# A change to a kernel

A Trainium2 kernel in Tile for eight cores. Each change is traced through the code before it is run; then its result is given, and at the end why.

## The inputs

From the reference program:

~~~python
kernel_name = 'mk_vit_tower_cls_d1_tok_img768_r4_cfebbf'
~~~

The reference program's inputs, by name, type and shape, before any split over the cores:

~~~text
x: bfloat16 [64, 3, 96, 96]
cls_tok: bfloat16 [1, 1, 192]
L0_tok_W: bfloat16 [192, 768]
L0_tok_b: bfloat16 [192]
L0_attn_W_Q: bfloat16 [12, 192, 64]
L0_attn_b_Q: bfloat16 [12, 64]
L0_attn_W_K: bfloat16 [12, 192, 64]
L0_attn_b_K: bfloat16 [12, 64]
L0_attn_W_V: bfloat16 [12, 192, 64]
L0_attn_b_V: bfloat16 [12, 64]
L0_attn_W_O: bfloat16 [12, 64, 192]
L0_attn_b_O: bfloat16 [192]
L0_ffn_gate_w: bfloat16 [192, 8]
L0_ffn_gate_b: bfloat16 [8]
L0_ffn_w1: bfloat16 [8, 192, 768]
L0_ffn_b1: bfloat16 [8, 768]
L0_ffn_w2: bfloat16 [8, 768, 192]
L0_ffn_b2: bfloat16 [8, 192]
~~~

## The kernel

This version passes the check below.

~~~python
import numpy as np
import ml_dtypes
import concourse.bass as bass
import concourse.tile as tile
from concourse import mybir
from concourse.libnrt import PhysicalAddress, logical_to_physical_core_id
from concourse.kernels.custom_comms.operand import get_peer_info
F32 = mybir.dt.float32
BF16 = mybir.dt.bfloat16
ACT = mybir.ActivationFunctionType
ALU = mybir.AluOpType
AX = mybir.AxisListType
ET = mybir.EngineType
NB = 8
S = 37
NT = NB * S
HT = NT // 2
M = HT // 2
D = 192
DP = 96
NH = 12
HP = 6
FF = 768
NE = 8
EPS = 1e-5
def input_shard_spec():
    return {"x": (("core_a", "core_b", "hbm"), None, None, None)}
C_ID, C_NID, C_MASK, C_TRI, C_W = 0, 128, 256, 320, 360
R_INC, R_IOTA, R_SEL, R_W = 0, M, M + 64, M + 64 + 512
CAP = 64
def _constants():
    c = np.zeros((128, C_W), np.float32)
    c[:, C_ID:C_ID + 128] = np.eye(128)
    c[:, C_NID:C_NID + 128] = -np.eye(128)
    for h in range(2):
        for q in range(S):
            r = 64 * h + q
            c[r, C_MASK + q] = -800.0
            c[r, C_TRI:C_TRI + S] = 1000.0 * (np.arange(S) > q)
    return c.astype(ml_dtypes.bfloat16)
def _route_constants():
    c = np.zeros((128, R_W), np.float32)
    c[:, R_INC:R_INC + M] = np.arange(128)[:, None] <= np.arange(M)[None, :]
    c[:, R_IOTA:R_IOTA + CAP] = 1 + np.arange(CAP)
    for g in range(4):
        for h in range(2):
            c[8 + 2 * g + h, R_SEL + 128 * g + 64 * h:R_SEL + 128 * g + 64 * h + 64] = 1.0
    return c.astype(ml_dtypes.bfloat16)
def _indicator():
    c = np.zeros((2, NB, S), np.float32)
    c[0, :, 1:] = 1.0
    c[1, :, 0] = 1.0
    return c.reshape(2, NT).astype(ml_dtypes.bfloat16)
def kernel(tc, ins, outs):
    nc = tc.nc
    ins = {k: v[tuple(slice(None) for _ in v.shape)] for k, v in ins.items()}
    out = outs[0][:, :, :]
    consts = nc.inline_tensor(_constants())
    rconsts = nc.inline_tensor(_route_constants())
    slotno = nc.inline_tensor((1.0 + np.arange(128) % CAP).astype(np.float32).reshape(128, 1))
    indic = nc.inline_tensor(_indicator())
    nc.scalar.preload_act_table_set("natural_log_exp_and_others")
    with tc.sbuf_pool(name="w", bufs=1) as wp, tc.sbuf_pool(name="t", bufs=3) as tp, tc.sbuf_pool(name="g", bufs=16) as gp, \
            tc.psum_pool(name="ps", bufs=4) as pp, tc.psum_pool(name="ps2", bufs=2) as pp2:
        def ps(shape, dt=F32):
            return pp.tile(shape, dt, name="bank")
        warm = wp.tile([128, 512], BF16, name="warm")
        nc.vector.memset(warm[:], 0.0)
        eps = wp.tile([128, 1], F32, name="eps")
        nc.vector.memset(eps[:], EPS)
        half = wp.tile([128, 2], F32, name="half")
        nc.gpsimd.memset(half[:], -0.5)
        ones = wp.tile([128, 128], BF16, name="ones")
        nc.gpsimd.memset(ones[:], 1.0)
        xr = [wp.tile([72, 16, 6, 16], BF16, name=f"x0{q}") for q in range(2)]
        def load_pixels(q):
            nc.sync.dma_start(out=xr[q][:].rearrange("p k j w -> p (k j w)"),
                              in_=ins["x"][4 * q:4 * q + 4].rearrange("b c (i k) w -> (b c i) (k w)", k=16))
        cst = wp.tile([128, C_W], BF16, name="cst")
        ident = cst[:, C_ID:C_ID + 128]
        wt = [wp.tile([128, FF], BF16, name="wt0"), wp.tile([64, FF], BF16, name="wt1")]
        ind = wp.tile([128, NT], BF16, name="ind")
        tb = wp.tile([128, D], BF16, name="tb")
        nc.vector.memset(tb[:], 0.0)
        nc.vector.memset(ind[:], 0.0)
        load_pixels(0)
        nc.scalar.dma_start(out=cst[:], in_=consts[:, :])
        nc.sync.dma_start(out=wt[0][:], in_=ins["L0_tok_W"][0:128, :])
        nc.scalar.dma_start(out=wt[1][:], in_=ins["L0_tok_W"][128:192, :])
        nc.sync.dma_start(out=tb[0:1], in_=ins["L0_tok_b"].rearrange("(a d) -> a d", a=1))
        nc.scalar.dma_start(out=tb[1:2], in_=ins["cls_tok"][0])
        nc.scalar.dma_start(out=ind[0:2, :], in_=indic[:, :])
        load_pixels(1)
        wqkv = []
        for nm in ("Q", "K", "V"):
            w = wp.tile([DP + 1, NH, 2, 64], BF16, name="w" + nm)
            nc.sync.dma_start(out=w[0:DP].rearrange("p h j e -> p h (j e)"),
                              in_=ins["L0_attn_W_" + nm].rearrange("h (p j) e -> p h (j e)", j=2))
            nc.gpsimd.dma_start(out=w[DP:DP + 1, :, 0, :], in_=ins["L0_attn_b_" + nm].rearrange("(a h) e -> a h e", a=1))
            wqkv.append(w)
        bO = wp.tile([128, D], BF16, name="bO")
        nc.gpsimd.dma_start(out=bO[:], in_=ins["L0_attn_b_O"].rearrange("(a d) -> a d", a=1).broadcast_to([128, D]))
        wO = wp.tile([128, HP, D], BF16, name="wO")
        nc.sync.dma_start(out=wO[:], in_=ins["L0_attn_W_O"].rearrange("(g h) e d -> (h e) g d", h=2))
        gw = wp.tile([DP + 1, 2, NE], BF16, name="gw")
        nc.gpsimd.dma_start(out=gw[0:DP], in_=ins["L0_ffn_gate_w"].rearrange("(p j) e -> p j e", j=2))
        nc.gpsimd.dma_start(out=gw[DP:DP + 1, 0, :], in_=ins["L0_ffn_gate_b"].rearrange("(a e) -> a e", a=1))
        b2 = wp.tile([128, D], BF16, name="b2")
        nc.gpsimd.memset(b2[:], 0.0)
        nc.gpsimd.dma_start(out=b2[0:NE, :], in_=ins["L0_ffn_b2"])
        w1 = wp.tile([DP + 1, NE, 2, FF], BF16, name="w1")
        w2 = wp.tile([128, NE, 6, D], BF16, name="w2")
        nc.gpsimd.dma_start(out=w1[DP:DP + 1, :, 0, :], in_=ins["L0_ffn_b1"].rearrange("(a e) h -> a e h", a=1))
        rc = wp.tile([128, R_W], BF16, name="rc")
        nc.sync.dma_start(out=rc[:], in_=rconsts[:, :])
        slot = wp.tile([128, 1], F32, name="slot")
        nc.gpsimd.dma_start(out=slot[:], in_=slotno[:, :])
        for e in range(NE):
            nc.sync.dma_start(out=w1[0:DP, e], in_=ins["L0_ffn_w1"][e].rearrange("(p j) h -> p j h", j=2))
            nc.sync.dma_start(out=w2[:, e], in_=ins["L0_ffn_w2"][e].rearrange("(k p) d -> p k d", p=128))
        XT = wp.tile([128, 2, 3, NB, S], BF16, name="XT")
        nc.vector.memset(XT[:, :, :, :, 0:1], 0.0)
        xT = wp.tile([DP + 1, 2, NT + 32], BF16, name="xT")
        nc.gpsimd.memset(xT[:, :, NT:NT + 32], 0.0)
        nc.gpsimd.memset(xT[DP:DP + 1, 0, 0:NT], 1.0)
        Xe = [wp.tile([DP + 1, 2, NE * CAP], BF16, name=f"Xe{q}") for q in range(2)]
        for t in Xe:
            nc.gpsimd.memset(t[DP:DP + 1, 0, :], 1.0)
        uT = wp.tile([DP + 1, 2, NT], BF16, name="uT")
        nc.gpsimd.memset(uT[DP:DP + 1, 0, :], 1.0)
        Ps = [wp.tile([128, HP, 2, 64], BF16, name=f"P{i}") for i in range(2)]
        for P in Ps:
            nc.gpsimd.memset(P[:], 0.0)
        tie = wp.tile([128, 2, NE], F32, name="tie")
        for e in range(NE):
            nc.gpsimd.memset(tie[:, :, e:e + 1], -1e-6 * e)
        gpad = [wp.tile([128, 2, 128], BF16, name=f"gpad{i}") for i in range(2)]
        for g in gpad:
            nc.gpsimd.memset(g[:], 0.0)
        pw = ps([128, 512])
        for _ in range(7):
            nc.tensor.matmul(pw[:], lhsT=warm[:, 0:128], rhs=warm[:], start=True, stop=True, skip_group_check=True)
        wT = wp.tile([128, 6, D], BF16, name="wT")
        def weights_T(k):
            p = ps([128, 2, D], BF16)
            for kk in range(2):
                for i, (h0, hn) in enumerate([(0, 128), (128, 64)]):
                    nc.tensor.transpose(p[:, kk, h0:h0 + hn], wt[i][:, 128 * (k + kk):128 * (k + kk) + 128], ident[0:hn, 0:hn])
            nc.scalar.copy(out=wT[:, k:k + 2, :], in_=p[:])
        def pixels(q):
            x1 = wp.tile([72, 6, 16, 16], BF16, name=f"x1{q}")
            nc.vector.tensor_copy(out=x1[:].rearrange("p j k w -> p k j w"), in_=xr[q][:])
            x1v = x1[:].rearrange("p j k w -> p j (k w)")
            for hf in range(2):
                p = ps([128, 6, 4, 3, 6], BF16)
                for j in range(6):
                    nc.tensor.transpose(p[:, j].rearrange("p b c i -> p (b c i)"), x1v[:, j, 128 * hf:128 * hf + 128], ident[0:72, 0:72])
                for c in range(3):
                    dst = XT[:, hf, c, 4 * q:4 * q + 4, 1:S].rearrange("p b (i j) -> p b i j", j=6)
                    src = p[:, :, :, c, :].rearrange("p j b i -> p b i j")
                    if c == 1:
                        nc.vector.tensor_copy(out=dst, in_=src)
                    else:
                        nc.scalar.copy(out=dst, in_=src)
        def cols(q, a):
            return slice(HT * q + a, HT * q + HT, 2)
        def layernorm(srcs, nm, pool=False):
            mv = tp.tile([128, 2, 2], F32, name="mv")
            for a in range(2):
                st = tp.tile([128, 6], F32, name="st")
                nc.vector.bn_stats(out=st[0:M], in_=srcs[a])
                nc.vector.bn_aggr(out=mv[0:M, a], in_=st[0:M])
            rs = tp.tile([128, 2, 2], F32, name="rs")
            if pool:
                nc.gpsimd.tensor_scalar(out=rs[0:M, 0], in0=mv[0:M, :, 1], scalar1=EPS, scalar2=None, op0=ALU.add)
                nc.gpsimd.tensor_tensor(out=rs[0:M, 1], in0=rs[0:M, 0], in1=half[0:M], op=ALU.pow)
            else:
                nc.scalar.activation(out=rs[0:M, 0], in_=mv[0:M, :, 1], func=ACT.Ln, bias=eps[0:M])
                nc.scalar.activation(out=rs[0:M, 1], in_=rs[0:M, 0], func=ACT.Exp, scale=-0.5)
            ys = []
            for a in range(2):
                y = tp.tile([128, D], BF16, name=f"{nm}{a}")
                nc.vector.tensor_scalar(out=y[0:M], in0=srcs[a], scalar1=mv[0:M, a, 0:1], scalar2=rs[0:M, 1, a:a + 1],
                                        op0=ALU.subtract, op1=ALU.mult)
                ys.append(y)
            return ys
        def to_columns(ys, dst, q, eng):
            p = ps([DP, 2, 2, M], BF16)
            for a in range(2):
                yv = ys[a][0:M].rearrange("t (p j) -> t j p", j=2)
                for j in range(2):
                    nc.tensor.transpose(p[:, j, a, :], yv[:, j], ident[0:M, 0:M])
            eng(out=dst[0:DP, :, HT * q:HT * q + HT].rearrange("p j (m a) -> p j m a", a=2),
                in_=p[:].rearrange("p j a m -> p j m a"))
        h0 = [None] * 2
        def embed(q):
            p = ps([128, 2, D])
            for a in range(2):
                for k in range(6):
                    nc.tensor.matmul(p[0:M, a], lhsT=XT[:, k % 2, k // 2].rearrange("p b s -> p (b s)")[:, cols(q, a)],
                                     rhs=wT[:, k, :], start=k == 0, stop=False)
                nc.tensor.matmul(p[0:M, a], lhsT=ind[:, cols(q, a)], rhs=tb[:], start=False, stop=True)
            ys = layernorm([p[0:M, a] for a in range(2)], "y")
            h0[q] = wp.tile([128, 2, D], F32, name=f"h0_{q}")
            nc.vector.tensor_add(out=h0[q][0:M], in0=p[0:M], in1=bO[0:M].unsqueeze(1).to_broadcast([M, 2, D]))
            return ys
        qk = wp.tile([128, 2 * HP, NT], BF16, name="qk")
        V = wp.tile([128, NB, HP, 64], BF16, name="V")
        alt = [0]
        def evac(out, in_):
            alt[0] ^= 1
            if alt[0]:
                nc.scalar.copy(out=out, in_=in_)
            else:
                nc.vector.tensor_copy(out=out, in_=in_)
        def proj_qk(q, s):
            p = ps([128, 3, HT])
            for i in range(3):
                g, kind = divmod(s + i, 2)
                for j in range(2):
                    r = DP + 1 - j
                    for hp in range(2):
                        nc.tensor.matmul(p[64 * hp:64 * hp + 64, i], lhsT=wqkv[kind][0:r, 2 * g + hp, j, :],
                                         rhs=xT[0:r, j, HT * q:HT * q + HT], start=j == 0, stop=j == 1, skip_group_check=True)
            evac(qk[:, s:s + 3, HT * q:HT * q + HT], p[:])
        def proj_v(b):
            p = ps([128, HP, 64])
            for j in range(2):
                r = DP + 1 - j
                wv = wqkv[2][0:r, :, j, :].rearrange("p (g h) e -> p h g e", h=2)
                for hp in range(2):
                    nc.tensor.matmul(p[64 * hp:64 * hp + 64], lhsT=xT[0:r, j, S * b:S * b + 64], rhs=wv[:, hp],
                                     start=j == 0, stop=j == 1, skip_group_check=True)
            evac(V[:, b], p[:])
        zT = wp.tile([128, HP, NT], BF16, name="zT")
        def sl(pr, i):
            return slice(74 * pr + S * i, 74 * pr + S * i + S)
        def scores(pr):
            sc = pp2.tile([128, 2, 512], F32, name="two")
            scv = sc[:, :, 0:HP * S].rearrange("p h (g k) -> p h g k", k=S)
            for hp in range(2):
                r0 = 64 * hp
                for i in range(2):
                    nc.tensor.matmul(scv[64 * i:64 * i + 64, hp], lhsT=cst[r0:r0 + S, C_MASK:C_MASK + 64],
                                     rhs=cst[r0:r0 + S, C_TRI:C_TRI + S].unsqueeze(1).to_broadcast([S, HP, S]),
                                     start=True, stop=False, skip_group_check=True)
            for g in range(HP):
                for hp in range(2):
                    r0 = 64 * hp
                    for i in range(2):
                        nc.tensor.matmul(scv[64 * i:64 * i + S, hp, g, :], lhsT=qk[r0:r0 + 64, 2 * g, sl(pr, i)],
                                         rhs=qk[r0:r0 + 64, 2 * g + 1, sl(pr, i)], start=False, stop=False, skip_group_check=True)
            mx = tp.tile([128, 2, HP], BF16, name="mx")
            with nc.allow_low_precision(reason="row max rounded to bf16"):
                nc.vector.tensor_reduce(out=mx[:], in_=scv, axis=AX.X, op=ALU.max)
            return scv, mx
        def softmax(pr, scv, mx):
            for hp in range(2):
                nc.tensor.matmul(scv[:, hp], lhsT=cst[:, C_NID:C_NID + 128], rhs=mx[:, hp].unsqueeze(2).to_broadcast([128, HP, S]),
                                 start=False, stop=True, skip_group_check=True)
            P = Ps[pr % 2]
            Pv = P[:, :, :, 0:S].rearrange("p g h k -> p h g k")
            nc.scalar.activation(out=Pv, in_=scv, func=ACT.Exp, scale=0.125)
            sm = tp.tile([128, 2, HP], F32, name="sm")
            nc.vector.tensor_reduce(out=sm[:], in_=Pv, axis=AX.X, op=ALU.add)
            rb = tp.tile([128, 2, HP], BF16, name="rb")
            with nc.allow_low_precision(reason="softmax weights are bf16"):
                nc.vector.reciprocal(out=rb[:], in_=sm[:])
            nc.vector.tensor_tensor(out=Pv, in0=Pv, in1=rb[:].unsqueeze(3).to_broadcast([128, 2, HP, S]), op=ALU.mult)
        def turn(pr):
            P = Ps[pr % 2]
            pt = ps([128, HP, 128], BF16)
            for g in range(HP):
                nc.tensor.transpose(pt[:, g, :], P[:, g].rearrange("p h k -> p (h k)"), ident)
            pT = tp.tile([128, HP, 2, S], BF16, name="pT")
            nc.scalar.copy(out=pT[:], in_=pt[:].rearrange("p g (i q) -> p g i q", i=2)[:, :, :, 0:S])
            return pT
        def values(pr, pT):
            z = pp2.tile([128, 2, 512], F32, name="two")
            zv = z[:, :, 0:HP * 2 * S].rearrange("p h (g i q) -> p h g i q", g=HP, i=2)
            for g in range(HP):
                for i in range(2):
                    for hp in range(2):
                        r0 = 64 * hp
                        nc.tensor.matmul(zv[r0:r0 + 64, hp, g, i, :], lhsT=V[r0:r0 + S, 2 * pr + i, g, :],
                                         rhs=pT[r0:r0 + S, g, i, :], start=True, stop=True, skip_group_check=True)
            zd = zT[:, :, 74 * pr:74 * pr + 74].rearrange("p g (i q) -> p g i q", i=2)
            nc.vector.tensor_copy(out=zd[0:64], in_=zv[0:64, 0])
            nc.scalar.copy(out=zd[64:128], in_=zv[64:128, 1])
        h1 = [None] * 2
        def attn_out(q):
            p = ps([128, 2, D])
            for a in range(2):
                for g in range(HP):
                    nc.tensor.matmul(p[0:M, a], lhsT=zT[:, g, cols(q, a)], rhs=wO[:, g, :], start=g == 0, stop=g == HP - 1)
            h = wp.tile([128, 2, D], F32, name=f"h1_{q}")
            nc.vector.tensor_add(out=h[0:M], in0=p[0:M], in1=h0[q][0:M])
            h1[q] = h
            return layernorm([h[0:M, a] for a in range(2)], "u", pool=q == 1)
        lgs = [None] * 2
        def logits(q, us):
            to_columns(us, uT, q, nc.vector.tensor_copy)
            p = ps([128, 2, NE])
            for a in range(2):
                for j in range(2):
                    r = DP + 1 - j
                    nc.tensor.matmul(p[0:M, a], lhsT=uT[0:r, j, cols(q, a)], rhs=gw[0:r, j, :], start=j == 0, stop=j == 1)
            lg = tp.tile([128, 2, NE], F32, name="lg")
            nc.vector.tensor_add(out=lg[0:M], in0=p[0:M], in1=tie[0:M])
            top = tp.tile([128, 2, 8], F32, name="top")
            for a in range(2):
                nc.vector.max(out=top[0:M, a], in_=lg[0:M, a])
            sel = tp.tile([128, 2, NE], BF16, name="sel")
            nc.vector.tensor_tensor(out=sel[0:M], in0=lg[0:M], in1=top[0:M, :, 1:2].to_broadcast([M, 2, NE]), op=ALU.is_ge)
            lgs[q] = (lg, top, sel)
        G = [[wp.tile([128, NE, CAP], BF16, name=f"G{q}{a}") for a in range(2)] for q in range(2)]
        def positions(q):
            lg, top, sel = lgs[q]
            p = ps([128, 2, NE])
            nc.tensor.matmul(p[0:M, 0], lhsT=rc[0:M, R_INC:R_INC + M], rhs=sel[0:M, 0], start=True, stop=True)
            nc.tensor.matmul(p[0:M, 1], lhsT=ones[0:M, 0:M], rhs=sel[0:M, 0], start=True, stop=False)
            nc.tensor.matmul(p[0:M, 1], lhsT=rc[0:M, R_INC:R_INC + M], rhs=sel[0:M, 1], start=False, stop=True)
            pos = gpad[q][0:M, :, NE:2 * NE]
            nc.vector.tensor_mul(out=pos, in0=p[0:M], in1=sel[0:M])
            for a in range(2):
                nc.vector.tensor_tensor(out=G[q][a][0:M], in0=rc[0:M, R_IOTA:R_IOTA + CAP].unsqueeze(1).to_broadcast([M, NE, CAP]),
                                        in1=gpad[q][0:M, a, NE:2 * NE].unsqueeze(2).to_broadcast([M, NE, CAP]), op=ALU.is_equal)
        def gather(q, us):
            p = pp2.tile([128, 2, 512], F32, name="two")
            for j in range(2):
                for a in range(2):
                    nc.tensor.matmul(p[0:DP, j], lhsT=us[a][0:M].rearrange("t (p j) -> t j p", j=2)[:, j],
                                     rhs=G[q][a][0:M].rearrange("t e s -> t (e s)"), start=a == 0, stop=a == 1)
            nc.scalar.copy(out=Xe[q][0:DP, 0], in_=p[0:DP, 0])
            nc.vector.tensor_copy(out=Xe[q][0:DP, 1], in_=p[0:DP, 1])
        def gate_values(q):
            lg, top, sel = lgs[q]
            t = tp.tile([128, 2, 1], F32, name="th")
            if q == 0:
                e2 = tp.tile([128, 2, 1], F32, name="e2")
                nc.vector.tensor_sub(out=e2[0:M], in0=top[0:M, :, 1:2], in1=top[0:M, :, 0:1])
                nc.scalar.activation(out=e2[0:M], in_=e2[0:M], func=ACT.Exp)
                d1 = tp.tile([128, 2, 1], F32, name="d1")
                nc.vector.tensor_scalar(out=d1[0:M], in0=e2[0:M], scalar1=1.0, scalar2=None, op0=ALU.add)
                nc.vector.reciprocal(out=d1[0:M], in_=d1[0:M])
                nc.vector.tensor_scalar(out=t[0:M], in0=d1[0:M], scalar1=2.0, scalar2=1.0, op0=ALU.mult, op1=ALU.subtract)
            else:
                nc.vector.tensor_sub(out=t[0:M], in0=top[0:M, :, 0:1], in1=top[0:M, :, 1:2])
                nc.scalar.activation(out=t[0:M], in_=t[0:M], func=ACT.Tanh, scale=0.5)
            g2 = tp.tile([128, 2, 1], F32, name="g2")
            nc.vector.tensor_scalar(out=g2[0:M], in0=t[0:M], scalar1=-0.5, scalar2=0.5, op0=ALU.mult, op1=ALU.add)
            s1 = tp.tile([128, 2, NE], F32, name="s1")
            nc.vector.tensor_tensor(out=s1[0:M], in0=lg[0:M], in1=top[0:M, :, 0:1].to_broadcast([M, 2, NE]), op=ALU.is_ge)
            nc.vector.tensor_mul(out=s1[0:M], in0=s1[0:M], in1=t[0:M].to_broadcast([M, 2, NE]))
            s2 = tp.tile([128, 2, NE], F32, name="s2")
            nc.vector.tensor_mul(out=s2[0:M], in0=sel[0:M], in1=g2[0:M].to_broadcast([M, 2, NE]))
            nc.vector.tensor_add(out=gpad[q][0:M, :, 0:NE], in0=s1[0:M], in1=s2[0:M])
        def scatter_weights(q):
            p = ps([128, 2, M], BF16)
            for a in range(2):
                nc.tensor.transpose(p[:, a], gpad[q][0:M, a], ident[0:M, 0:M])
            gT = tp.tile([128, 2, M], BF16, name="gT")
            nc.vector.tensor_copy(out=gT[:], in_=p[:])
            pg = ps([128, 4, NE])
            for g in range(4):
                for a in range(2):
                    nc.tensor.matmul(pg[:, g], lhsT=G[q][a][0:M, 2 * g:2 * g + 2].rearrange("t e s -> t (e s)"),
                                     rhs=gpad[q][0:M, a, 0:NE], start=a == 0, stop=a == 1)
            gs = tp.tile([128, 4], F32, name="gs")
            pgf = pg[:].rearrange("p g e -> p (g e)")
            for h in range(2):
                nc.vector.tensor_copy(out=gs[64 * h:64 * h + 64], in_=pgf[64 * h:64 * h + 64, h::10])
            p = pp2.tile([128, 2, 512], F32, name="two")
            for g in range(4):
                nc.tensor.matmul(p[:, g // 2, HT * (g % 2):HT * (g % 2) + HT], lhsT=rc[:, R_SEL + 128 * g:R_SEL + 128 * g + 128],
                                 rhs=gT[:].rearrange("p a m -> p (a m)"), start=True, stop=True, skip_group_check=True)
            GT = tp.tile([128, 4, HT], BF16, name="GT")
            nc.vector.tensor_scalar(out=GT[:].rearrange("p (b g) t -> p b (g t)", b=2), in0=p[:, :, 0:2 * HT],
                                    scalar1=slot[:, 0:1], scalar2=None, op0=ALU.is_equal)
            return gT, gs, GT
        def up(q, e):
            p = ps([128, 6, CAP])
            for k in range(6):
                for j in range(2):
                    r = DP + 1 - j
                    nc.tensor.matmul(p[:, k], lhsT=w1[0:r, e, j, 128 * k:128 * k + 128], rhs=Xe[q][0:r, j, CAP * e:CAP * e + CAP],
                                     start=j == 0, stop=j == 1, skip_group_check=True)
            gl = gp.tile([128, 6, CAP], BF16, name="gl")
            nc.scalar.activation(out=gl[:], in_=p[:], func=ACT.Gelu)
            return gl
        def down(q, g, gl, gs, Y):
            p = ps([128, D])
            for k in range(6):
                for h in range(2):
                    nc.tensor.matmul(p[64 * h:64 * h + 64], lhsT=gl[2 * g + h][:, k, :], rhs=w2[:, 2 * g + h, k, :],
                                     start=k == 0, stop=k == 5, skip_group_check=True)
            if g % 2:
                nc.scalar.mul(out=Y[:, g], in_=p[:], mul=gs[:, g:g + 1])
            else:
                nc.vector.tensor_scalar(out=Y[:, g], in0=p[:], scalar1=gs[:, g:g + 1], scalar2=None, op0=ALU.mult)
        res = wp.tile([128, 2, 2, D], BF16, name="res")
        def combine(q, gT, GT, Y):
            p = ps([128, 2, D])
            for a in range(2):
                nc.tensor.matmul(p[0:M, a], lhsT=gT[:, a], rhs=b2[:], start=True, stop=False)
                for g in range(4):
                    nc.tensor.matmul(p[0:M, a], lhsT=GT[:, g, M * a:M * a + M], rhs=Y[:, g], start=False, stop=g == 3)
            nc.vector.tensor_add(out=res[0:M, q], in0=p[0:M], in1=h1[q][0:M])
        pixels(0)
        for k in range(0, 6, 2):
            weights_T(k)
        ya = embed(0)
        pixels(1)
        to_columns(ya, xT, 0, nc.vector.tensor_copy)
        yb = embed(1)
        for s in range(0, 12, 3):
            proj_qk(0, s)
        to_columns(yb, xT, 1, nc.vector.tensor_copy)
        s0 = scores(0)
        for b in range(2):
            proj_v(b)
        s1 = scores(1)
        for b in range(2, 4):
            proj_v(b)
        softmax(0, *s0)
        proj_qk(1, 0)
        proj_qk(1, 3)
        softmax(1, *s1)
        t0 = turn(0)
        proj_qk(1, 6)
        proj_qk(1, 9)
        t1 = turn(1)
        values(0, t0)
        s2 = scores(2)
        for b in range(4, 6):
            proj_v(b)
        values(1, t1)
        s3 = scores(3)
        for b in range(6, 8):
            proj_v(b)
        ua = attn_out(0)
        softmax(2, *s2)
        softmax(3, *s3)
        logits(0, ua)
        t2 = turn(2)
        positions(0)
        values(2, t2)
        gate_values(0)
        t3 = turn(3)
        gather(0, ua)
        values(3, t3)
        wa = scatter_weights(0)
        ub = attn_out(1)
        gla = [up(0, e) for e in range(4)]
        logits(1, ub)
        gla += [up(0, e) for e in range(4, 8)]
        positions(1)
        Ya = wp.tile([128, 4, D], BF16, name="Ya")
        for g in range(4):
            down(0, g, gla, wa[1], Ya)
        combine(0, wa[0], wa[2], Ya)
        gather(1, ub)
        gate_values(1)
        wb = scatter_weights(1)
        glb = [up(1, e) for e in range(8)]
        Yb = wp.tile([128, 4, D], BF16, name="Yb")
        for g in range(4):
            down(1, g, glb, wb[1], Yb)
        combine(1, wb[0], wb[2], Yb)
        recv = [wp.tile([128, 8, 2, D], BF16, name=f"recv{q}") for q in range(2)]
        with tc.collective(replica_groups=[list(range(8))], shared_outs=[r[:] for r in recv], sems=2) as cc:
            for arm in tc.SwitchCoreId([ET.Pool, ET.SP], n=128):
                rank = arm.logical % 8
                base = arm.logical - rank
                if rank:
                    dst = next(PhysicalAddress.from_rid_pnc(arm.pa.rid, q) for q in range(8)
                               if PhysicalAddress.from_rid_pnc(arm.pa.rid, q).to_logical() == base)
                    info = get_peer_info(arm.pa, dst)
                    for q in range(2):
                        cc.remote_dma(recv[q][0:M, rank], res[0:M, q], remote_sem=cc.sems[q], pid=dst.pnc,
                                      routing_id=dst.rid, dma_engine_mask=info.peer_dma_mask)
                else:
                    total = 0
                    for q in range(8):
                        src = PhysicalAddress.from_rid_pnc(arm.pa.rid, q)
                        if src.phys != arm.pa.phys:
                            total += get_peer_info(src, arm.pa).peer_dma_mask.bit_count()
                    cc.wait_entry_barrier(synchronizes=[r[:] for r in recv])
                    ov = out.rearrange("(r q b) s d -> q r (b s d)", r=8, q=2).rearrange("q r (m x) -> m q r x", m=M)
                    for q in range(2):
                        nc.sync.dma_start(out=ov[:, q, 0], in_=res[0:M, q].rearrange("m a d -> m (a d)"))
                        cc.wait_inc(cc.sems[q], total, acquire=[recv[q][:]])
                        for r0, r1 in ((1, 4), (4, 8)):
                            nc.sync.dma_start(out=ov[:, q, r0:r1], in_=recv[q][0:M, r0:r1].rearrange("m r a d -> m r (a d)"))
~~~

## The check

Each version is built for the chip and then run in the instruction-level simulator with its race detector on. The run must end, and the outputs must be finite and agree with the reference within bounds. A version can fail by a data race, a semaphore race, a deadlock, NaN or inf, wrong values, a read of memory that it has not written, or a refusal by the build. The simulator fills memory that was never written with NaN and refuses most reads of bytes that still belong to an earlier tile. Tile gives a tile its slot at its first write; tiles of one tag take their slots in the order in which the code first writes them, while other ready work may be reordered; a deadlock over slots is found when the kernel is built.

## Change 1, to the kernel above

~~~diff
--- before.py
+++ after.py
@@ -61,9 +61,11 @@
     indic = nc.inline_tensor(_indicator())
     nc.scalar.preload_act_table_set("natural_log_exp_and_others")
     with tc.sbuf_pool(name="w", bufs=1) as wp, tc.sbuf_pool(name="t", bufs=3) as tp, tc.sbuf_pool(name="g", bufs=16) as gp, \
-            tc.psum_pool(name="ps", bufs=4) as pp, tc.psum_pool(name="ps2", bufs=2) as pp2:
+            tc.psum_pool(name="ps", bufs=3) as pp, tc.psum_pool(name="sm", bufs=1) as pp1, tc.psum_pool(name="ps2", bufs=2) as pp2:
         def ps(shape, dt=F32):
             return pp.tile(shape, dt, name="bank")
+        def ps1(shape, dt=F32):
+            return pp1.tile(shape, dt, name="small")
         warm = wp.tile([128, 512], BF16, name="warm")
         nc.vector.memset(warm[:], 0.0)
         eps = wp.tile([128, 1], F32, name="eps")
@@ -120,14 +122,15 @@
             nc.sync.dma_start(out=w2[:, e], in_=ins["L0_ffn_w2"][e].rearrange("(k p) d -> p k d", p=128))
         XT = wp.tile([128, 2, 3, NB, S], BF16, name="XT")
         nc.vector.memset(XT[:, :, :, :, 0:1], 0.0)
-        xT = wp.tile([DP + 1, 2, NT + 32], BF16, name="xT")
-        nc.gpsimd.memset(xT[:, :, NT:NT + 32], 0.0)
-        nc.gpsimd.memset(xT[DP:DP + 1, 0, 0:NT], 1.0)
+        xT = [wp.tile([DP + 1, 2, HT + 32], BF16, name=f"xT{q}") for q in range(2)]
+        uT = [wp.tile([DP + 1, 2, HT], BF16, name=f"uT{q}") for q in range(2)]
+        for q in range(2):
+            nc.gpsimd.memset(xT[q][:, :, HT:HT + 32], 0.0)
+            nc.gpsimd.memset(xT[q][DP:DP + 1, 0, 0:HT], 1.0)
+            nc.gpsimd.memset(uT[q][DP:DP + 1, 0, :], 1.0)
         Xe = [wp.tile([DP + 1, 2, NE * CAP], BF16, name=f"Xe{q}") for q in range(2)]
         for t in Xe:
             nc.gpsimd.memset(t[DP:DP + 1, 0, :], 1.0)
-        uT = wp.tile([DP + 1, 2, NT], BF16, name="uT")
-        nc.gpsimd.memset(uT[DP:DP + 1, 0, :], 1.0)
         Ps = [wp.tile([128, HP, 2, 64], BF16, name=f"P{i}") for i in range(2)]
         for P in Ps:
             nc.gpsimd.memset(P[:], 0.0)
@@ -184,13 +187,13 @@
                                         op0=ALU.subtract, op1=ALU.mult)
                 ys.append(y)
             return ys
-        def to_columns(ys, dst, q, eng):
-            p = ps([DP, 2, 2, M], BF16)
+        def to_columns(ys, dst, eng):
+            p = ps1([DP, 2, 2, M], BF16)
             for a in range(2):
                 yv = ys[a][0:M].rearrange("t (p j) -> t j p", j=2)
                 for j in range(2):
                     nc.tensor.transpose(p[:, j, a, :], yv[:, j], ident[0:M, 0:M])
-            eng(out=dst[0:DP, :, HT * q:HT * q + HT].rearrange("p j (m a) -> p j m a", a=2),
+            eng(out=dst[0:DP, :, 0:HT].rearrange("p j (m a) -> p j m a", a=2),
                 in_=p[:].rearrange("p j a m -> p j m a"))
         h0 = [None] * 2
         def embed(q):
@@ -206,13 +209,11 @@
             return ys
         qk = wp.tile([128, 2 * HP, NT], BF16, name="qk")
         V = wp.tile([128, NB, HP, 64], BF16, name="V")
-        alt = [0]
-        def evac(out, in_):
-            alt[0] ^= 1
-            if alt[0]:
+        def evac(dve, out, in_):
+            if dve:
+                nc.vector.tensor_copy(out=out, in_=in_)
+            else:
                 nc.scalar.copy(out=out, in_=in_)
-            else:
-                nc.vector.tensor_copy(out=out, in_=in_)
         def proj_qk(q, s):
             p = ps([128, 3, HT])
             for i in range(3):
@@ -221,17 +222,17 @@
                     r = DP + 1 - j
                     for hp in range(2):
                         nc.tensor.matmul(p[64 * hp:64 * hp + 64, i], lhsT=wqkv[kind][0:r, 2 * g + hp, j, :],
-                                         rhs=xT[0:r, j, HT * q:HT * q + HT], start=j == 0, stop=j == 1, skip_group_check=True)
-            evac(qk[:, s:s + 3, HT * q:HT * q + HT], p[:])
+                                         rhs=xT[q][0:r, j, 0:HT], start=j == 0, stop=j == 1, skip_group_check=True)
+            evac(q == 0 and s % 2, qk[:, s:s + 3, HT * q:HT * q + HT], p[:])
         def proj_v(b):
             p = ps([128, HP, 64])
             for j in range(2):
                 r = DP + 1 - j
                 wv = wqkv[2][0:r, :, j, :].rearrange("p (g h) e -> p h g e", h=2)
                 for hp in range(2):
-                    nc.tensor.matmul(p[64 * hp:64 * hp + 64], lhsT=xT[0:r, j, S * b:S * b + 64], rhs=wv[:, hp],
+                    nc.tensor.matmul(p[64 * hp:64 * hp + 64], lhsT=xT[b // 4][0:r, j, S * (b % 4):S * (b % 4) + 64], rhs=wv[:, hp],
                                      start=j == 0, stop=j == 1, skip_group_check=True)
-            evac(V[:, b], p[:])
+            evac(False, V[:, b], p[:])
         zT = wp.tile([128, HP, NT], BF16, name="zT")
         def sl(pr, i):
             return slice(74 * pr + S * i, 74 * pr + S * i + S)
@@ -260,13 +261,14 @@
                                  start=False, stop=True, skip_group_check=True)
             P = Ps[pr % 2]
             Pv = P[:, :, :, 0:S].rearrange("p g h k -> p h g k")
-            nc.scalar.activation(out=Pv, in_=scv, func=ACT.Exp, scale=0.125)
+            ex = nc.scalar.activation(out=Pv, in_=scv, func=ACT.Exp, scale=0.125)
             sm = tp.tile([128, 2, HP], F32, name="sm")
             nc.vector.tensor_reduce(out=sm[:], in_=Pv, axis=AX.X, op=ALU.add)
             rb = tp.tile([128, 2, HP], BF16, name="rb")
             with nc.allow_low_precision(reason="softmax weights are bf16"):
                 nc.vector.reciprocal(out=rb[:], in_=sm[:])
             nc.vector.tensor_tensor(out=Pv, in0=Pv, in1=rb[:].unsqueeze(3).to_broadcast([128, 2, HP, S]), op=ALU.mult)
+            return ex
         def turn(pr):
             P = Ps[pr % 2]
             pt = ps([128, HP, 128], BF16)
@@ -299,12 +301,12 @@
             return layernorm([h[0:M, a] for a in range(2)], "u", pool=q == 1)
         lgs = [None] * 2
         def logits(q, us):
-            to_columns(us, uT, q, nc.vector.tensor_copy)
-            p = ps([128, 2, NE])
+            to_columns(us, uT[q], nc.vector.tensor_copy)
+            p = ps1([128, 2, NE])
             for a in range(2):
                 for j in range(2):
                     r = DP + 1 - j
-                    nc.tensor.matmul(p[0:M, a], lhsT=uT[0:r, j, cols(q, a)], rhs=gw[0:r, j, :], start=j == 0, stop=j == 1)
+                    nc.tensor.matmul(p[0:M, a], lhsT=uT[q][0:r, j, a:HT:2], rhs=gw[0:r, j, :], start=j == 0, stop=j == 1)
             lg = tp.tile([128, 2, NE], F32, name="lg")
             nc.vector.tensor_add(out=lg[0:M], in0=p[0:M], in1=tie[0:M])
             top = tp.tile([128, 2, 8], F32, name="top")
@@ -316,7 +318,7 @@
         G = [[wp.tile([128, NE, CAP], BF16, name=f"G{q}{a}") for a in range(2)] for q in range(2)]
         def positions(q):
             lg, top, sel = lgs[q]
-            p = ps([128, 2, NE])
+            p = ps1([128, 2, NE])
             nc.tensor.matmul(p[0:M, 0], lhsT=rc[0:M, R_INC:R_INC + M], rhs=sel[0:M, 0], start=True, stop=True)
             nc.tensor.matmul(p[0:M, 1], lhsT=ones[0:M, 0:M], rhs=sel[0:M, 0], start=True, stop=False)
             nc.tensor.matmul(p[0:M, 1], lhsT=rc[0:M, R_INC:R_INC + M], rhs=sel[0:M, 1], start=False, stop=True)
@@ -356,12 +358,12 @@
             nc.vector.tensor_mul(out=s2[0:M], in0=sel[0:M], in1=g2[0:M].to_broadcast([M, 2, NE]))
             nc.vector.tensor_add(out=gpad[q][0:M, :, 0:NE], in0=s1[0:M], in1=s2[0:M])
         def scatter_weights(q):
-            p = ps([128, 2, M], BF16)
+            p = ps1([128, 2, M], BF16)
             for a in range(2):
                 nc.tensor.transpose(p[:, a], gpad[q][0:M, a], ident[0:M, 0:M])
             gT = tp.tile([128, 2, M], BF16, name="gT")
             nc.vector.tensor_copy(out=gT[:], in_=p[:])
-            pg = ps([128, 4, NE])
+            pg = ps1([128, 4, NE])
             for g in range(4):
                 for a in range(2):
                     nc.tensor.matmul(pg[:, g], lhsT=G[q][a][0:M, 2 * g:2 * g + 2].rearrange("t e s -> t (e s)"),
@@ -410,51 +412,45 @@
         for k in range(0, 6, 2):
             weights_T(k)
         ya = embed(0)
-        pixels(1)
-        to_columns(ya, xT, 0, nc.vector.tensor_copy)
-        yb = embed(1)
+        to_columns(ya, xT[0], nc.vector.tensor_copy)
         for s in range(0, 12, 3):
             proj_qk(0, s)
-        to_columns(yb, xT, 1, nc.vector.tensor_copy)
         s0 = scores(0)
-        for b in range(2):
-            proj_v(b)
         s1 = scores(1)
-        for b in range(2, 4):
+        for b in range(4):
             proj_v(b)
         softmax(0, *s0)
-        proj_qk(1, 0)
-        proj_qk(1, 3)
         softmax(1, *s1)
         t0 = turn(0)
-        proj_qk(1, 6)
-        proj_qk(1, 9)
+        values(0, t0)
         t1 = turn(1)
-        values(0, t0)
+        values(1, t1)
+        ua = attn_out(0)
+        pixels(1)
+        yb = embed(1)
+        to_columns(yb, xT[1], nc.vector.tensor_copy)
+        for s in range(0, 12, 3):
+            proj_qk(1, s)
         s2 = scores(2)
-        for b in range(4, 6):
+        s3 = scores(3)
+        for b in range(4, 8):
             proj_v(b)
-        values(1, t1)
-        s3 = scores(3)
-        for b in range(6, 8):
-            proj_v(b)
-        ua = attn_out(0)
         softmax(2, *s2)
-        softmax(3, *s3)
+        last = softmax(3, *s3)
+        t2 = turn(2)
+        values(2, t2)
+        t3 = turn(3)
+        values(3, t3)
         logits(0, ua)
-        t2 = turn(2)
         positions(0)
-        values(2, t2)
+        gather(0, ua)
         gate_values(0)
-        t3 = turn(3)
-        gather(0, ua)
-        values(3, t3)
         wa = scatter_weights(0)
         ub = attn_out(1)
-        gla = [up(0, e) for e in range(4)]
         logits(1, ub)
-        gla += [up(0, e) for e in range(4, 8)]
         positions(1)
+        with tc.issue_after(last.ins):
+            gla = [up(0, e) for e in range(8)]
         Ya = wp.tile([128, 4, D], BF16, name="Ya")
         for g in range(4):
             down(0, g, gla, wa[1], Ya)
~~~

### Trace

1. The hunks, in order.
- Pools: `ps` goes from bufs=4 to bufs=3. A PSUM pool `sm` with bufs=1 is added, with helper `ps1` and tag `small`.
- Tiles: `xT` and `uT` become lists of two. `xT{q}` is [97, 2, 180] and `uT{q}` is [97, 2, 148], with their memsets redone.
- `to_columns`: PSUM comes from `ps1`, the `q` argument is dropped, and the destination is columns 0:HT.
- `evac`: the alternation counter is replaced by a `dve` argument.
- `proj_qk` and `proj_v`: they read `xT[q]` and `xT[b // 4]` with local columns.
- `softmax` returns the Exp instruction.
- `logits`, `positions` and `scatter_weights`: their small PSUM tiles move to `small`. `logits` reads `uT[q][0:r, j, a:HT:2]`.
- Main sequence: half 0 attention comes first, then `pixels(1)` and half 1, then routing. `up(0, e)` is wrapped in `tc.issue_after(last.ins)`.

2. PSUM space. Tag `bank` takes 3 slots of one bank, since its largest tile is `proj_qk` at 3*148*4 = 1776 B. Tag `small` takes one: the largest user shown is `to_columns` at 2*2*74*2 = 592 B. Tag `two` takes 2 slots of 4096 B, which is 4 banks. The sum 3+1+4 = 8 equals the eight banks that the Trainium skill's PSUM page gives.

3. Can `small`, with one slot, lock up? Its first writes in code order are `to_columns(ya)`, `to_columns(yb)`, `to_columns(ua)`, logits 0, positions 0, scatter `p`, scatter `pg`, `to_columns(ub)`, logits 1, positions 1, scatter `p`, scatter `pg`. It is enough here that each tile has its last reader ahead of the next first write.
- `to_columns` is read only by its `eng(...)` copy.
- logits is read only by `tensor_add(out=lg...)`.
- positions is read only by `tensor_mul(out=pos...)`.
- Scatter `p` is read by `tensor_copy(out=gT[:]...)`, which stands before the `pg` matmuls. The later `p = pp2.tile(...)` is another tag.
- `pg` is read by the two `gs` copies.

No reader waits for a later `small` tile, so the single slot turns over every time.

4. `bank` with three slots. Every `ps(...)` user finishes its reads inside its own function: weights copy, pixel copies, bn_stats plus the `h0` add, `evac`, the `pT` copy, the `h1` add, Gelu, the Y scaling, the `res` add. `pw` has no reader and ends with its seventh matmul. No two `bank` tiles need to be held across a later first write, so three slots suffice for progress.

5. `two`, bufs=2, under the new sequence: scores0 (slot A), scores1 (B), values0, values1, scores2, scores3, values2, values3, gather0, scatter0, gather1, scatter1. values0 needs A, whose last reader is the Exp of `softmax(0, *s0)`, earlier in code. values1 needs B, freed by `softmax(1)`, also earlier. scores2 and scores3 wait on the `zd` copies of values0 and values1. values2 waits on the Exp of softmax2. No cycle forms. The question whether scores3 precedes a needed release closes the same way, as values(1) stands above it.

6. The `t` pool, bufs=3. `u0`, `u1`, `lg`, `top`, `sel`, `gT`, `gs` and `GT` each have two tiles in all, so even the long life of `ua` up to `gather(0, ua)` costs nothing. `mx` has four tiles: the fourth (scores3) reuses the one softmax0 has read, earlier in code. `pT` has four, each read by the `values` directly after its `turn`. `mv` and `rs` have four, each read within `layernorm`.

7. `xT` bytes. `to_columns` writes rows 0:96, both j, columns 0:148. The memsets write row 96, j=0, columns 0:148 as ones, and rows 0:97, both j, columns 148:180 as zeros.
- `proj_qk` at j=0 reads rows 0:97 and at j=1 rows 0:96, columns 0:148. All are written.
- `proj_v` at b=0 reads 0:64.
- At b=3 it reads 111:175, inside 180, of which 148:175 is zero.
- At b=4, b//4=1 and b%4=0, so it reads 0:64 of `xT[1]`.
- At b=7 it reads 111:175 of `xT[1]`.

Formerly b=3 ran into image 4's columns. Those output rows are 37..63 of each 64-row group of V, and `values` reads only `V[r0:r0 + S, ...]`, so the difference is not seen. All 64 rows of each V group are still written.

8. `uT` bytes. `a:HT:2` gives 74 columns for a=0 (0..146) and for a=1 (1..147), the same tokens as `cols(q, a)` in the old tile. Row 96, j=0 is memset to ones per q. At j=1 only 96 rows are read, so the unwritten row 96 there stays unread.

9. Producers before consumers in the moved sequence.
- `embed(0)` reads XT columns 0..147, images 0..3, written by `pixels(0)` and the memset of column 0. It needs nothing from `pixels(1)`, which still precedes `embed(1)`.
- `scores(0)` and `scores(1)` read `qk` columns 0..147, written by the four `proj_qk(0, s)`, s=0,3,6,9, covering 12 rows.
- `values(0)` and `values(1)` read V images 0..3, written by the b-loop above them.
- `attn_out(0)` reads zT 0..147, written by values 0 and 1, and `h0[0]`.
- Half 1: `proj_qk(1, s)` precedes scores 2 and 3, `proj_v` 4..7 precedes values 2 and 3, and `attn_out(1)` follows both.
- `gather(0, ua)` follows `positions(0)`, which writes G. `scatter_weights(0)` follows `gate_values(0)`, which writes the first 8 columns of gpad.

10. Reuse of `Ps`. softmax2 overwrites `Ps[0]` after `turn(0)` in code, and softmax3 overwrites `Ps[1]` after `turn(1)`. These are tile accesses, so the write-after-read edges are tracked. Columns 37..63 keep their memset zeros, because Exp writes only `0:S`.

11. Accumulation bits in `small`. The Trainium skill's PSUM page says a `first_mm` matmul clears bits for the whole bank on its quadrants. In logits, a=0 closes its two-matmul group before a=1 starts. In positions, column 0 is a single matmul, then column 1 runs start, then accumulate. In `pg`, each g ends before the next starts. Tiles of the same slot do not overlap in life, so no open group is cleared. From one tile of this slot to the next, the tensor and vector engines touching this bank are ordered by the slot's release.

12. Is `issue_after` able to close a loop? `last` is the ScalarE Exp of softmax3. Within the block ScalarE gets only eight Gelus, each gaining an order edge to that Exp. Up matmuls may fill three `bank` slots before it. The Exp needs scores3, its negated-max matmuls in `two`, and `qk` of half 1, whose `bank` tiles are first written earlier in code. None waits on a Gelu. The edge points backwards, so there is no cycle. The form `last.ins` of the returned object is not shown elsewhere. The name `ex` is bound and returned by `softmax`, so `last` is not None.

13. `evac(q == 0 and s % 2, ...)` gives 0, 1, 0, 1 for q=0 and False for q=1. Both branches read PSUM and write bf16 in SBUF, legal for VectorE and ScalarE. `alt` has no remaining user. All three `to_columns` call sites pass the new argument list. `gla` still holds 8 tiles and `glb` 8, equal to 16 `gl` slots. SBUF grows by 192 B.

14. Weighing. No fault was found. The collective part is untouched. The riskiest new access is `proj_v`'s read of 111:175 in each half tile, closed by `memset(xT[q][:, :, HT:HT + 32], 0.0)`. Next is the one-slot `small` tag, closed by the `gT` copy standing before `pg`. The residual doubt is the builder's acceptance of `last.ins`. The forecast is a pass.

Verdict before the run: it passes the check (chance of passing: 91 in 100).

### Result

The version passed the check.

## Why change 1 passed

A near version read memory that it had not written, or went out of bounds:

~~~text
concourse.bass_interp.WorkerFailure: Worker process crashed during simulation: 1 (exit code 1), 2 (exit code 1), 3 (exit code 1), 4 (exit code 1), 5 (exit code 1), 6 (exit code 1), 7 (exit code 1), 8 (exit code 1)
Worker 1 raised RuntimeError: Attempt to read data for sbuf tensor xT_186 (id: 29) accessed memory that's partially uninitialized
(The other workers' errors are in this exception's `raised`, and on stderr.)
~~~

From that version to this one (the hunks that bear on the fault; 5 others are left out):

~~~diff
--- before.py
+++ after.py
@@ -123,12 +123,13 @@
         XT = wp.tile([128, 2, 3, NB, S], BF16, name="XT")
         nc.vector.memset(XT[:, :, :, :, 0:1], 0.0)
-        xT = wp.tile([DP + 1, 2, NT + 32], BF16, name="xT")
-        nc.gpsimd.memset(xT[:, :, NT:NT + 32], 0.0)
-        nc.gpsimd.memset(xT[DP:DP + 1, 0, 0:NT], 1.0)
+        xT = [wp.tile([DP + 1, 2, HT + 32], BF16, name=f"xT{q}") for q in range(2)]
+        uT = [wp.tile([DP + 1, 2, HT], BF16, name=f"uT{q}") for q in range(2)]
+        for q in range(2):
+            nc.gpsimd.memset(xT[q][:, :, HT:HT + 32], 0.0)
+            nc.gpsimd.memset(xT[q][DP:DP + 1, 0, 0:HT], 1.0)
+            nc.gpsimd.memset(uT[q][DP:DP + 1, 0, :], 1.0)
         Xe = [wp.tile([DP + 1, 2, NE * CAP], BF16, name=f"Xe{q}") for q in range(2)]
         for t in Xe:
             nc.gpsimd.memset(t[DP:DP + 1, 0, :], 1.0)
-        uT = wp.tile([DP + 1, 2, NT], BF16, name="uT")
-        nc.gpsimd.memset(uT[DP:DP + 1, 0, :], 1.0)
         Ps = [wp.tile([128, HP, 2, 64], BF16, name=f"P{i}") for i in range(2)]
         for P in Ps:
@@ -230,5 +231,5 @@
                 wv = wqkv[2][0:r, :, j, :].rearrange("p (g h) e -> p h g e", h=2)
                 for hp in range(2):
-                    nc.tensor.matmul(p[64 * hp:64 * hp + 64], lhsT=xT[0:r, j, S * b:S * b + 64], rhs=wv[:, hp],
+                    nc.tensor.matmul(p[64 * hp:64 * hp + 64], lhsT=xT[b // 4][0:r, j, S * (b % 4):S * (b % 4) + 64], rhs=wv[:, hp],
                                      start=j == 0, stop=j == 1, skip_group_check=True)
             evac(False, V[:, b], p[:])
@@ -428,5 +429,5 @@
         pixels(1)
         yb = embed(1)
-        to_columns(yb, xT, 1, nc.vector.tensor_copy)
+        to_columns(yb, xT[1], nc.vector.tensor_copy)
         for s in range(0, 12, 3):
             proj_qk(1, s)
~~~

The most fragile place is `proj_v(3)`. Each image has 37 tokens but `proj_v` reads 64 columns, so b=3 reads 111:175, which is 27 columns past the half's 148. In this version those columns lie in `xT[0]`, and `nc.gpsimd.memset(xT[q][:, :, HT:HT + 32], 0.0)` fills 148:180 before the read. The resulting V rows 37..63 of each group are never used, since `values` takes `V[r0:r0 + S, ...]`.

The near version kept one `xT` of 328 columns, zeroed only from 296. With half 0 attention moved first, `to_columns(yb, xT, 1, ...)` came after `proj_v(3)`. Rows 0:96 of columns 148:175 were then unwritten. The message names `xT_186` as "partially uninitialized" but no instruction. `proj_v(3)` is left by elimination: of the half 0 readers, b=2 ends at 138 and `proj_qk(0, s)` at 148.

In the kernel before the change the same overrun was protected by order: `to_columns(yb, xT, 1, ...)` stood before every `proj_v`. The deciding rule, that a matmul's read of never-written memory is refused, comes from the check and the message.

On a chip. No chip run of this version is shown, and a pass in the simulator leaves that open.

The trace in hindsight. The forecast was right. Step 7 decided it: it gave 111:175 inside 180, with 148:175 zero. Step 2 is false where it says of `bank` that "its largest tile is `proj_qk` at 3*148*4 = 1776 B". The warm-up tile `ps([128, 512])` is larger, 512*4 = 2048 B. That is still exactly one bank, so the sum 3+1+4 = 8 stands. Step 4's list of reads leaves out one: in `embed`, the `tensor_scalar` of `layernorm` also reads `p`, still inside the function, so its conclusion stands. Step 12 is false where it says "Up matmuls may fill three `bank` slots before it": the `bank` tile of `turn(3)` stands earlier in code and is first written after that Exp, and tiles of one tag are first written in code order, so no `up` tile can take a slot before the Exp. The absence of a cycle holds all the more. The pass settles step 12's open doubt, whether `tc.issue_after(last.ins)` is accepted; that step rested on a form not shown elsewhere.

To carry over. When half of a pipeline is moved ahead of the other over a shared tile, check padded reads that run past the half's own columns: the columns read must already be written, for instance by the neighbour's write or, as here, by the half's own initialised tail.
